# A change to a kernel

A Trainium2 kernel in Tile for eight cores. Each change is traced through the code before it is run; then its result is given, and at the end why.

## The inputs

From the reference program:

~~~python
kernel_name = 'mk_adj_ffn_d1_adj_r2_4711d5'
~~~

The reference program's inputs, by name, type and shape, before any split over the cores:

~~~text
x: bfloat16 [8, 1024, 128]
adj: bfloat16 [8, 1024, 1024]
L0_gnn_W1: bfloat16 [5, 128, 256]
L0_gnn_b1: bfloat16 [5, 256]
L0_gnn_W2: bfloat16 [5, 256, 128]
L0_gnn_b2: bfloat16 [5, 128]
L0_gnn_fusion_w: bfloat16 [5]
L0_ffn_Wr: bfloat16 [128, 8]
L0_ffn_br: bfloat16 [8]
L0_ffn_ln_g: bfloat16 [8, 128]
L0_ffn_ln_b: bfloat16 [8, 128]
L0_ffn_W1: bfloat16 [8, 128, 512]
L0_ffn_b1: bfloat16 [8, 512]
L0_ffn_W2: bfloat16 [8, 512, 128]
L0_ffn_b2: bfloat16 [8, 128]
~~~

## The kernel

This version passes the check below.

~~~python
import numpy as np
import ml_dtypes
import concourse.bass as bass
import concourse.tile as tile
from concourse import mybir
from concourse.libnrt import (
    PhysicalAddress,
    get_dma_mask_from_physical,
    logical_to_physical_core_id,
)
F32 = mybir.dt.float32
BF = mybir.dt.bfloat16
U32 = mybir.dt.uint32
ALU = mybir.AluOpType
ACT = mybir.ActivationFunctionType
AX = mybir.AxisListType
PSUM = bass.MemoryType.PSUM
GROUPS = [
    list(range(25)),
    [0, 1, 2, 3, 4, 5, 6, 7, 8],
    [0, 9, 10, 11, 12, 13, 14],
    [6, 7, 8, 12, 13, 14],
    [3, 4, 5, 9, 10, 11],
]
EPS = 1e-5
def input_shard_spec():
    eight = ("core_a", "core_b", "hbm")
    return {"x": (eight, None, None), "adj": (eight, None, None)}
def kernel(tc, ins, outs):
    nc = tc.nc
    v, s, t, g, sp = nc.vector, nc.scalar, nc.tensor, nc.gpsimd, nc.sync
    x_in = ins["x"]
    out = outs[0]
    bfc = np.zeros((128, 128), np.float32)
    bfc[:, :] = np.eye(128)
    ident_d = nc.inline_tensor(bfc.astype(ml_dtypes.bfloat16), "k_ident")
    fc = np.zeros((128, 8 + 125 + 5 + 25), np.float32)
    fc[:, 0:8] = np.arange(8)[None, :]
    cm = np.zeros((25, 5, 25), np.float32)
    rm = np.zeros((25, 5), np.float32)
    for gi, idx in enumerate(GROUPS):
        cm[:, gi, idx] = 1.0
        rm[idx, gi] = 1.0
    fc[:25, 8:133] = cm.reshape(25, 125)
    fc[:25, 133:138] = rm
    fc[:25, 138:163] = np.eye(25)
    fconst_d = nc.inline_tensor(fc, "k_fconst")
    with (
        tc.tile_pool(name="c", bufs=1) as cp,
        tc.tile_pool(name="w", bufs=2) as wp,
        tc.tile_pool(name="hp", bufs=4) as hp,
        tc.tile_pool(name="psa", bufs=2, space=PSUM) as psa,
        tc.tile_pool(name="psh", bufs=2, space=PSUM) as psh,
        tc.tile_pool(name="psy", bufs=2, space=PSUM) as psy,
    ):
        xt = cp.tile([128, 8, 128], BF, name="xt")
        sp.dma_start(out=xt[:], in_=x_in[0].rearrange("(c p) d -> p c d", p=128))
        ident = cp.tile([128, 128], BF, name="ident")
        s.dma_start(out=ident[:], in_=ident_d[:, :])
        fconst = cp.tile([128, 163], F32, name="fconst")
        s.dma_start(out=fconst[:], in_=fconst_d[:, :])
        wr = cp.tile([128, 8], BF, name="wr")
        sp.dma_start(out=wr[:], in_=ins["L0_ffn_Wr"][:, :])
        adjt = cp.tile([25, 25], BF, name="adjt")
        sp.dma_start(out=adjt[:], in_=ins["adj"][0, 0:25, 0:25])
        rows = cp.tile([26, 128], BF, name="rows")
        sp.dma_start(out=rows[0:8, :], in_=ins["L0_ffn_ln_g"][:, :])
        sp.dma_start(out=rows[8:16, :], in_=ins["L0_ffn_ln_b"][:, :])
        s.dma_start(
            out=rows[16:26, :],
            in_=ins["L0_gnn_b1"].rearrange("g (c p) -> (g c) p", p=128),
        )
        brb = cp.tile([128, 8], BF, name="brb")
        s.dma_start(out=brb[:], in_=ins["L0_ffn_br"][:].partition_broadcast(128))
        fwb = cp.tile([32, 5], BF, name="fwb")
        s.dma_start(out=fwb[:], in_=ins["L0_gnn_fusion_w"][:].partition_broadcast(32))
        w1 = cp.tile([128, 8, 512], BF, name="w1")
        w2 = cp.tile([128, 8, 4, 128], BF, name="w2")
        b1 = cp.tile([128, 8, 4], BF, name="b1")
        b2 = cp.tile([8, 128], BF, name="b2")
        gw1 = cp.tile([128, 5, 256], BF, name="gw1")
        gw2 = cp.tile([128, 5, 2, 128], BF, name="gw2")
        s2 = cp.tile([26, 5, 128], BF, name="s2")
        sp.dma_start(out=gw1[:], in_=ins["L0_gnn_W1"].rearrange("g d h -> d g h"))
        g.dma_start(out=b1[:], in_=ins["L0_ffn_b1"].rearrange("e (p c) -> p e c", c=4))
        sp.dma_start(
            out=gw2[:], in_=ins["L0_gnn_W2"].rearrange("g (c p) d -> p g c d", p=128)
        )
        g.dma_start(out=s2[25:26, :, :], in_=ins["L0_gnn_b2"][:, :].unsqueeze(0))
        g.dma_start(out=b2[:], in_=ins["L0_ffn_b2"][:, :])
        w1d = ins["L0_ffn_W1"].rearrange("e d h -> d e h")
        w2d = ins["L0_ffn_W2"].rearrange("e (p c) d -> p e c d", c=4)
        for q in range(4):
            es = slice(2 * q, 2 * q + 2)
            sp.dma_start(out=w1[:, es, :], in_=w1d[:, es, :])
            g.dma_start(out=w2[:, es, :, :], in_=w2d[:, es, :, :])
        iota8 = fconst[:, 0:8]
        nwp = cp.tile([32, 8], F32, name="nwp")
        fw32 = cp.tile([32, 5], F32, name="fw32")
        v.tensor_copy(fw32[:], fwb[:])
        v.tensor_reduce(nwp[:, 5:6], fw32[:], op=ALU.max, axis=AX.X, negate=True)
        s.activation(nwp[:, 0:5], fw32[:], ACT.Exp, bias=nwp[:, 5:6], accum_out=nwp[:, 6:7])
        v.reciprocal(nwp[:, 7:8], nwp[:, 6:7])
        nwm = cp.tile([25, 5], F32, name="nwm")
        v.scalar_tensor_tensor(
            out=nwm[:], in0=nwp[0:25, 0:5], scalar=nwp[0:25, 7:8],
            in1=fconst[0:25, 133:138], op0=ALU.mult, op1=ALU.mult,
        )
        a25 = cp.tile([25, 25], F32, name="a25")
        v.tensor_tensor(a25[:], adjt[:], fconst[0:25, 138:163], ALU.add)
        a5 = cp.tile([25, 5, 25], F32, name="a5")
        v.tensor_tensor(
            a5[:], a25[:].unsqueeze(1).to_broadcast([25, 5, 25]),
            fconst[0:25, 8:133].rearrange("p (g m) -> p g m", g=5), ALU.mult,
        )
        deg = cp.tile([25, 4, 5], F32, name="deg")
        v.tensor_reduce(deg[:, 0, :], a5[:], op=ALU.add, axis=AX.X)
        v.tensor_single_scalar(deg[:, 1, :], deg[:, 0, :], 0.0, op=ALU.is_equal)
        v.tensor_tensor(deg[:, 2, :], deg[:, 0, :], deg[:, 1, :], ALU.add)
        s.activation(deg[:, 2, :], deg[:, 2, :], ACT.Sqrt)
        v.reciprocal(deg[:, 3, :], deg[:, 2, :])
        v.tensor_scalar(deg[:, 1, :], deg[:, 1, :], -1.0, 1.0, ALU.mult, ALU.add)
        v.tensor_tensor(deg[:, 3, :], deg[:, 3, :], deg[:, 1, :], ALU.mult)
        v.tensor_tensor(deg[:, 3, :], deg[:, 3, :], fconst[0:25, 133:138], ALU.mult)
        dinv = deg[:, 3, :]
        an = cp.tile([25, 5, 25], BF, name="an")
        v.tensor_tensor(an[:], a5[:], dinv.unsqueeze(2).to_broadcast([25, 5, 25]), ALU.mult)
        pn = psa.tile([25, 5, 25], F32, name="pn", tag="a")
        for gi in range(5):
            t.matmul(pn[:, gi, :], lhsT=an[:, gi, :], rhs=ident[0:25, 0:25], start=True, stop=True)
        nt = cp.tile([26, 5, 25], BF, name="nt")
        v.memset(nt[:], 1.0)
        v.tensor_tensor(nt[0:25], pn[:], dinv.unsqueeze(2).to_broadcast([25, 5, 25]), ALU.mult)
        st = cp.tile([128, 8, 6], F32, name="st")
        mv = cp.tile([128, 8, 2], F32, name="mv")
        for c in range(8):
            v.bn_stats(st[:, c, :], xt[:, c, :])
            v.bn_aggr(mv[:, c, :], st[:, c, :])
        sd0 = cp.tile([128, 2], F32, name="sd0")
        v.tensor_scalar(sd0[:, 0:1], mv[:, 0, 1:2], 1.0, EPS, ALU.mult, ALU.add)
        s.activation(sd0[:, 0:1], sd0[:, 0:1], ACT.Sqrt)
        v.reciprocal(sd0[:, 1:2], sd0[:, 0:1])
        xg = cp.tile([25, 128], BF, name="xg")
        v.tensor_scalar(
            xg[:], xt[0:25, 0, :], mv[0:25, 0, 0:1], sd0[0:25, 1:2], ALU.subtract, ALU.mult
        )
        prow = psa.tile([128, 26], BF, name="prow", tag="a")
        t.transpose(prow[:], rows[:], ident[0:26, 0:26])
        colf = cp.tile([128, 26], F32, name="colf")
        v.tensor_copy(colf[:], prow[:])
        lbt = cp.tile([128, 8], BF, name="lbt")
        v.tensor_copy(lbt[:], prow[:, 8:16])
        pagg = psa.tile([128, 5, 25], F32, name="pagg", tag="a")
        t.matmul(pagg[:].rearrange("p g n -> p (g n)"), lhsT=xg[:],
                 rhs=nt[0:25].rearrange("p g n -> p (g n)"), start=True, stop=True)
        aggt = cp.tile([128, 5, 25], BF, name="aggt")
        v.tensor_copy(aggt[:], pagg[:])
        ph = psa.tile([128, 5, 2, 25], F32, name="ph", tag="a")
        for gi in range(5):
            for c in range(2):
                t.matmul(ph[:, gi, c, :], lhsT=gw1[:, gi, c * 128:(c + 1) * 128],
                         rhs=aggt[:, gi, :], start=True, stop=True)
        hg = cp.tile([128, 10, 25], F32, name="hg")
        v.tensor_tensor(hg[:], ph[:].rearrange("p g c n -> p (g c) n"),
                        colf[:, 16:26].unsqueeze(2).to_broadcast([128, 10, 25]), ALU.add)
        hgb = cp.tile([128, 10, 25], BF, name="hgb")
        v.tensor_single_scalar(hgb[:], hg[:], 0.0, op=ALU.max)
        for (lo, hi) in ((0, 4), (4, 5)):
            ps2 = psa.tile([25, 4, 128], F32, name="ps2", tag="a")
            for gi in range(lo, hi):
                for c in range(2):
                    t.matmul(ps2[:, gi - lo, :], lhsT=hgb[:, gi * 2 + c, :],
                             rhs=gw2[:, gi, c, :], start=(c == 0), stop=(c == 1))
            v.tensor_copy(s2[0:25, lo:hi, :], ps2[:, 0:hi - lo, :])
        og = cp.tile([25, 5, 128], F32, name="og")
        for (lo, hi) in ((0, 4), (4, 5)):
            po = psa.tile([25, 4, 128], F32, name="po", tag="a")
            for gi in range(lo, hi):
                t.matmul(po[:, gi - lo, :], lhsT=nt[:, gi, :], rhs=s2[:, gi, :], start=True, stop=True)
            for gi in range(lo, hi):
                v.tensor_scalar(og[:, gi, :], po[:, gi - lo, :], 0.0, nwm[:, gi:gi + 1], ALU.max, ALU.mult)
        fus = cp.tile([25, 128], F32, name="fus")
        v.tensor_reduce(fus[:], og[:].rearrange("p g d -> p d g"), op=ALU.add, axis=AX.X)
        x0 = cp.tile([128, 128], F32, name="x0")
        v.tensor_copy(x0[:], xt[:, 0, :])
        v.tensor_tensor(x0[0:25, :], x0[0:25, :], fus[:], ALU.add)
        x0b = cp.tile([128, 128], BF, name="x0b")
        v.tensor_copy(x0b[:], x0[:])
        v.bn_stats(st[:, 0, :], x0[:])
        v.bn_aggr(mv[:, 0, :], st[:, 0, :])
        rr = cp.tile([128, 8, 2], F32, name="rr")
        v.tensor_single_scalar(rr[:, :, 0], mv[:, :, 1], EPS, op=ALU.add)
        v.tensor_scalar(rr[:, :, 1], mv[:, :, 1], 1.0 + EPS, EPS * EPS, ALU.mult, ALU.add)
        s.activation(rr[:], rr[:], ACT.Sqrt)
        v.reciprocal(rr[:], rr[:])
        ones = cp.tile([128, 128], BF, name="ones")
        v.memset(ones[:], 1.0)
        psS = psa.tile([128, 8], F32, name="psS", tag="a")
        t.matmul(psS[:], lhsT=ones[:], rhs=wr[:], start=True, stop=True)
        sS = cp.tile([128, 8], F32, name="sS")
        v.tensor_copy(sS[:], psS[:])
        xT = cp.tile([128, 8, 128], BF, name="xT")
        xnT = cp.tile([128, 8, 128], BF, name="xnT")
        plg = psy.tile([128, 8, 8], F32, name="plg", tag="lg", bufs=1)
        for hf in (1, 0):
            pt = psa.tile([128, 4, 128], BF, name="pt", tag="a")
            pt2 = psa.tile([128, 4, 128], BF, name="pt2", tag="a")
            for k in range(4):
                c = hf * 4 + k
                src = x0b[:] if c == 0 else xt[:, c, :]
                t.transpose(pt[:, k, :], src, ident[:])
                xn = wp.tile([128, 128], BF, name="xn")
                v.tensor_scalar(xn[:], x0[:] if c == 0 else xt[:, c, :], mv[:, c, 0:1],
                                rr[:, c, 1:2], ALU.subtract, ALU.mult)
                t.transpose(pt2[:, k, :], xn[:], ident[:])
            s.copy(xT[:, hf * 4:hf * 4 + 4, :], pt[:])
            v.tensor_copy(xnT[:, hf * 4:hf * 4 + 4, :], pt2[:])
            for k in range(4):
                c = hf * 4 + k
                t.matmul(plg[:, c, :], lhsT=xT[:, c, :], rhs=wr[:], start=True, stop=True)
        z = cp.tile([128, 8, 8], F32, name="z")
        z2 = cp.tile([128, 8, 8], F32, name="z2")
        v.tensor_tensor(z2[:], mv[:, :, 0:1].to_broadcast([128, 8, 8]),
                        sS[:].unsqueeze(1).to_broadcast([128, 8, 8]), ALU.mult)
        v.tensor_tensor(z[:], plg[:], z2[:], ALU.subtract)
        v.tensor_tensor(z[:], z[:], rr[:, :, 0:1].to_broadcast([128, 8, 8]), ALU.mult)
        v.tensor_tensor(z[:], z[:], brb[:].unsqueeze(1).to_broadcast([128, 8, 8]), ALU.add)
        mx = cp.tile([128, 8, 8], F32, name="mx")
        mi = cp.tile([128, 8, 8], U32, name="mi")
        for c in range(8):
            v.max_with_indices(mx[:, c, :], mi[:, c, :], z[:, c, :])
        dl = cp.tile([128, 8], F32, name="dl")
        wt = cp.tile([128, 2, 8], F32, name="wt")
        v.tensor_tensor(dl[:], mx[:, :, 0], mx[:, :, 1], ALU.subtract)
        s.activation(dl[:], dl[:], ACT.Tanh, scale=0.5)
        v.tensor_scalar(wt[:, 0, :], dl[:], 0.5, 0.5, ALU.mult, ALU.add)
        v.tensor_scalar(wt[:, 1, :], dl[:], -0.5, 0.5, ALU.mult, ALU.add)
        we = cp.tile([128, 8, 8], F32, name="we")
        oh = cp.tile([128, 8, 8], F32, name="oh")
        i8b = iota8.unsqueeze(1).to_broadcast([128, 8, 8])
        v.tensor_tensor(we[:], i8b, mi[:, :, 0:1].to_broadcast([128, 8, 8]), ALU.is_equal)
        v.tensor_tensor(we[:], we[:], wt[:, 0, :].unsqueeze(2).to_broadcast([128, 8, 8]), ALU.mult)
        v.tensor_tensor(oh[:], i8b, mi[:, :, 1:2].to_broadcast([128, 8, 8]), ALU.is_equal)
        v.tensor_tensor(oh[:], oh[:], wt[:, 1, :].unsqueeze(2).to_broadcast([128, 8, 8]), ALU.mult)
        v.tensor_tensor(we[:], we[:], oh[:], ALU.add)
        web = cp.tile([128, 8, 8], BF, name="web")
        v.tensor_copy(web[:], we[:])
        w1g = cp.tile([128, 8, 512], BF, name="w1g")
        pb = psy.tile([128, 8, 4], F32, name="pb", tag="pb", bufs=1)
        w1v = w1[:].rearrange("p e (m c) -> p e c m", c=4)
        w1gv = w1g[:].rearrange("p e (m c) -> p e c m", c=4)
        b1f = cp.tile([128, 8, 4], F32, name="b1f")
        for e in range(8):
            g.tensor_scalar(w1g[:, e, :], w1[:, e, :], colf[:, e:e + 1], None, ALU.mult)
            for hc in range(4):
                t.matmul(pb[:, e, hc:hc + 1], lhsT=w1v[:, e, hc, :], rhs=lbt[:, e:e + 1],
                         start=True, stop=True)
            v.tensor_tensor(b1f[:, e, :], pb[:, e, :], b1[:, e, :], ALU.add)
        acc = cp.tile([128, 8, 128], F32, name="acc")
        wT = cp.tile([8, 8, 128], BF, name="wT")
        for hf in (1, 0):
            pw = psa.tile([8, 4, 128], BF, name="pw", tag="a")
            for k in range(4):
                t.transpose(pw[:, k, :], web[:, hf * 4 + k, :], ident[:])
            v.tensor_copy(wT[:, hf * 4:hf * 4 + 4, :], pw[:])
            pi = psa.tile([128, 4, 128], F32, name="pi", tag="a")
            for k in range(4):
                t.matmul(pi[:, k, :], lhsT=wT[:, hf * 4 + k, :], rhs=b2[:], start=True, stop=True)
            lo = hf * 4
            if hf == 0:
                v.tensor_tensor(acc[:, 0, :], pi[:, 0, :], x0[:], ALU.add)
                v.tensor_tensor(acc[:, 1:4, :], pi[:, 1:4, :], xt[:, 1:4, :], ALU.add)
            else:
                v.tensor_tensor(acc[:, 4:8, :], pi[:], xt[:, 4:8, :], ALU.add)
        ob = cp.tile([128, 8, 128], BF, name="ob")
        rcv = cp.tile([128, 8, 8, 128], BF, name="rcv")
        for hf in (1, 0):
            lo = hf * 4
            for e in range(8):
                hT = hp.tile([128, 4, 512], BF, name="hT")
                for hc in range(4):
                    p1 = psh.tile([128, 512], F32, name="p1")
                    t.matmul(p1[:], lhsT=w1gv[:, e, hc, :],
                             rhs=xnT[:, lo:lo + 4, :].rearrange("p c n -> p (c n)"), start=True, stop=True)
                    s.activation(hT[:, hc, :], p1[:], ACT.Gelu, bias=b1f[:, e, hc:hc + 1])
                y = psy.tile([128, 4, 128], F32, name="y")
                for k in range(4):
                    for hc in range(4):
                        t.matmul(y[:, k, :], lhsT=hT[:, hc, k * 128:(k + 1) * 128],
                                 rhs=w2[:, e, hc, :], start=(hc == 0), stop=(hc == 3))
                for k in range(4):
                    c = lo + k
                    v.scalar_tensor_tensor(
                        out=ob[:, c, :] if e == 7 else acc[:, c, :], in0=y[:, k, :],
                        scalar=we[:, c, e:e + 1], in1=acc[:, c, :], op0=ALU.mult, op1=ALU.add)
        with tc.collective(replica_groups=[list(range(8))], shared_outs=[rcv[:]], sems=2) as cc:
            for arm in tc.SwitchCoreId([mybir.EngineType.Pool], n=128):
                r = arm.logical % 8
                node = arm.node_id_4
                root = logical_to_physical_core_id(arm.logical - r, node, trn_type="TRN2")
                me = arm.pa.phys
                if r == 0:
                    cc.wait_entry_barrier(synchronizes=[rcv[:]])
                    tot = 0
                    for rr_ in range(1, 8):
                        o = logical_to_physical_core_id(arm.logical + rr_, node, trn_type="TRN2")
                        tot += bin(get_dma_mask_from_physical(o, root)).count("1")
                    for hf in (1, 0):
                        cc.wait_inc(cc.sems[hf], tot, acquire=[rcv[:]])
                    g.dma_start(
                        out=out[1:8].rearrange("r (c p) d -> p r c d", p=128), in_=rcv[:, 1:8])
                    g.dma_start(
                        out=out[0].rearrange("(c p) d -> p c d", p=128), in_=ob[:])
                else:
                    pa = PhysicalAddress.from_phys(root, node_id=node)
                    mask = get_dma_mask_from_physical(me, root)
                    for hf in (1, 0):
                        cc.remote_dma(
                            rcv[:, r, hf * 4:hf * 4 + 4, :], ob[:, hf * 4:hf * 4 + 4, :],
                            remote_sem=cc.sems[hf], pid=pa.pnc, routing_id=pa.rid,
                            dma_engine_mask=mask)
~~~

## The check

Each version is built for the chip and then run in the instruction-level simulator with its race detector on. The run must end, and the outputs must be finite and agree with the reference within bounds. A version can fail by a data race, a semaphore race, a deadlock, NaN or inf, wrong values, a read of memory that it has not written, or a refusal by the build. The simulator fills memory that was never written with NaN and refuses most reads of bytes that still belong to an earlier tile. Tile gives a tile its slot at its first write; tiles of one tag take their slots in the order in which the code first writes them, while other ready work may be reordered; a deadlock over slots is found when the kernel is built.

## Change 1, to the kernel above

~~~diff
--- before.py
+++ after.py
@@ -11,10 +11,12 @@
 F32 = mybir.dt.float32
 BF = mybir.dt.bfloat16
 U32 = mybir.dt.uint32
+I32 = mybir.dt.int32
 ALU = mybir.AluOpType
 ACT = mybir.ActivationFunctionType
 AX = mybir.AxisListType
 PSUM = bass.MemoryType.PSUM
+ENG = mybir.EngineType
 GROUPS = [
     list(range(25)),
     [0, 1, 2, 3, 4, 5, 6, 7, 8],
@@ -23,18 +25,30 @@
     [3, 4, 5, 9, 10, 11],
 ]
 EPS = 1e-5
+CAP = 64
+CAP1 = 64
 def input_shard_spec():
     eight = ("core_a", "core_b", "hbm")
     return {"x": (eight, None, None), "adj": (eight, None, None)}
 def kernel(tc, ins, outs):
     nc = tc.nc
     v, s, t, g, sp = nc.vector, nc.scalar, nc.tensor, nc.gpsimd, nc.sync
+    bf = ml_dtypes.bfloat16
     x_in = ins["x"]
     out = outs[0]
-    bfc = np.zeros((128, 128), np.float32)
-    bfc[:, :] = np.eye(128)
-    ident_d = nc.inline_tensor(bfc.astype(ml_dtypes.bfloat16), "k_ident")
-    fc = np.zeros((128, 8 + 125 + 5 + 25), np.float32)
+    cb_np = np.zeros((128, 640), np.float32)
+    cb_np[:, 0:128] = np.eye(128)
+    cb_np[:, 128:256] = np.triu(np.ones((128, 128)))
+    cm_ = np.eye(128)
+    cm_[127, 0:127] = -1.0
+    cb_np[:, 256:384] = cm_
+    for n in range(25):
+        cb_np[n, 384 + (n % 2) * 128 + n // 2] = 1.0
+    cb_d = nc.inline_tensor(cb_np.astype(bf), "k_cb")
+    io_np = np.zeros((128, CAP, 8), np.float32)
+    io_np[:, :, :] = (np.arange(CAP) + 1 + CAP1 - CAP)[None, :, None]
+    io_d = nc.inline_tensor(io_np.reshape(128, CAP * 8).astype(bf), "k_io")
+    fc = np.zeros((128, 163), np.float32)
     fc[:, 0:8] = np.arange(8)[None, :]
     cm = np.zeros((25, 5, 25), np.float32)
     rm = np.zeros((25, 5), np.float32)
@@ -44,72 +58,252 @@
     fc[:25, 8:133] = cm.reshape(25, 125)
     fc[:25, 133:138] = rm
     fc[:25, 138:163] = np.eye(25)
-    fconst_d = nc.inline_tensor(fc, "k_fconst")
+    fc_d = nc.inline_tensor(fc, "k_fc")
     with (
         tc.tile_pool(name="c", bufs=1) as cp,
         tc.tile_pool(name="w", bufs=2) as wp,
         tc.tile_pool(name="hp", bufs=4) as hp,
-        tc.tile_pool(name="psa", bufs=2, space=PSUM) as psa,
-        tc.tile_pool(name="psh", bufs=2, space=PSUM) as psh,
+        tc.tile_pool(name="ps1", bufs=3, space=PSUM) as ps1,
         tc.tile_pool(name="psy", bufs=2, space=PSUM) as psy,
+        tc.tile_pool(name="psm", bufs=3, space=PSUM) as psm,
     ):
         xt = cp.tile([128, 8, 128], BF, name="xt")
-        sp.dma_start(out=xt[:], in_=x_in[0].rearrange("(c p) d -> p c d", p=128))
-        ident = cp.tile([128, 128], BF, name="ident")
-        s.dma_start(out=ident[:], in_=ident_d[:, :])
+        xv = x_in[0].rearrange("(g p k) d -> p g k d", p=128, k=2)
+        xt4 = xt[:].rearrange("p (g k) d -> p g k d", k=2)
+        cb = cp.tile([128, 640], BF, name="cb")
+        io = cp.tile([128, CAP, 8], BF, name="io")
         fconst = cp.tile([128, 163], F32, name="fconst")
-        s.dma_start(out=fconst[:], in_=fconst_d[:, :])
         wr = cp.tile([128, 8], BF, name="wr")
-        sp.dma_start(out=wr[:], in_=ins["L0_ffn_Wr"][:, :])
-        adjt = cp.tile([25, 25], BF, name="adjt")
-        sp.dma_start(out=adjt[:], in_=ins["adj"][0, 0:25, 0:25])
+        brb = cp.tile([128, 8], BF, name="brb")
         rows = cp.tile([26, 128], BF, name="rows")
-        sp.dma_start(out=rows[0:8, :], in_=ins["L0_ffn_ln_g"][:, :])
-        sp.dma_start(out=rows[8:16, :], in_=ins["L0_ffn_ln_b"][:, :])
-        s.dma_start(
-            out=rows[16:26, :],
-            in_=ins["L0_gnn_b1"].rearrange("g (c p) -> (g c) p", p=128),
-        )
-        brb = cp.tile([128, 8], BF, name="brb")
-        s.dma_start(out=brb[:], in_=ins["L0_ffn_br"][:].partition_broadcast(128))
-        fwb = cp.tile([32, 5], BF, name="fwb")
-        s.dma_start(out=fwb[:], in_=ins["L0_gnn_fusion_w"][:].partition_broadcast(32))
         w1 = cp.tile([128, 8, 512], BF, name="w1")
         w2 = cp.tile([128, 8, 4, 128], BF, name="w2")
-        b1 = cp.tile([128, 8, 4], BF, name="b1")
-        b2 = cp.tile([8, 128], BF, name="b2")
+        b1r = cp.tile([128, 512], BF, name="b1r")
+        b2b = cp.tile([128, 8, 128], BF, name="b2b")
         gw1 = cp.tile([128, 5, 256], BF, name="gw1")
         gw2 = cp.tile([128, 5, 2, 128], BF, name="gw2")
         s2 = cp.tile([26, 5, 128], BF, name="s2")
-        sp.dma_start(out=gw1[:], in_=ins["L0_gnn_W1"].rearrange("g d h -> d g h"))
-        g.dma_start(out=b1[:], in_=ins["L0_ffn_b1"].rearrange("e (p c) -> p e c", c=4))
-        sp.dma_start(
-            out=gw2[:], in_=ins["L0_gnn_W2"].rearrange("g (c p) d -> p g c d", p=128)
-        )
-        g.dma_start(out=s2[25:26, :, :], in_=ins["L0_gnn_b2"][:, :].unsqueeze(0))
-        g.dma_start(out=b2[:], in_=ins["L0_ffn_b2"][:, :])
+        adjt = cp.tile([25, 25], BF, name="adjt")
+        fwb = cp.tile([32, 5], BF, name="fwb")
+        x25 = cp.tile([25, 128], BF, name="x25")
+        ones = cp.tile([128, 128], BF, name="ones")
+        ef = cp.tile([128, 8, 128], BF, name="ef")
         w1d = ins["L0_ffn_W1"].rearrange("e d h -> d e h")
         w2d = ins["L0_ffn_W2"].rearrange("e (p c) d -> p e c d", c=4)
-        for q in range(4):
-            es = slice(2 * q, 2 * q + 2)
-            sp.dma_start(out=w1[:, es, :], in_=w1d[:, es, :])
-            g.dma_start(out=w2[:, es, :, :], in_=w2d[:, es, :, :])
+        v.memset(ones[:], 1.0)
+        v.memset(b1r[:], 0.0)
+        v.memset(ef[:], 0.0)
+        sp.dma_start(out=xt4[:, 3], in_=xv[:, 3])
+        s.dma_start(out=cb[:], in_=cb_d[:, :])
+        sp.dma_start(out=xt4[:, 0:3], in_=xv[:, 0:3])
+        sp.dma_start(out=wr[:], in_=ins["L0_ffn_Wr"][:, :])
+        s.dma_start(out=brb[:], in_=ins["L0_ffn_br"][:].partition_broadcast(128))
+        sp.dma_start(out=rows[0:8, :], in_=ins["L0_ffn_ln_g"][:, :])
+        sp.dma_start(out=rows[8:16, :], in_=ins["L0_ffn_ln_b"][:, :])
+        s.dma_start(out=rows[16:26, :], in_=ins["L0_gnn_b1"].rearrange("g (c p) -> (g c) p", p=128))
+        s.dma_start(out=fconst[:], in_=fc_d[:, :])
+        g.dma_start(out=fwb[:], in_=ins["L0_gnn_fusion_w"][:].partition_broadcast(32))
+        g.dma_start(out=b1r[0:8, :], in_=ins["L0_ffn_b1"][:, :])
+        sp.dma_start(out=w1[:, 0:2], in_=w1d[:, 0:2])
+        s.dma_start(out=io[:].rearrange("p c e -> p (c e)"), in_=io_d[:, :])
+        g.dma_start(out=x25[:], in_=x_in[0, 0:25, :])
+        g.dma_start(out=adjt[:], in_=ins["adj"][0, 0:25, 0:25])
+        sp.dma_start(out=w1[:, 2:5], in_=w1d[:, 2:5])
+        sp.dma_start(out=w2[:, 0:4], in_=w2d[:, 0:4])
+        sp.dma_start(out=w1[:, 5:8], in_=w1d[:, 5:8])
+        g.dma_start(out=b2b[:], in_=ins["L0_ffn_b2"][:, :].partition_broadcast(128))
+        sp.dma_start(out=w2[:, 4:8], in_=w2d[:, 4:8])
+        g.dma_start(out=gw1[:], in_=ins["L0_gnn_W1"].rearrange("g d h -> d g h"))
+        g.dma_start(out=gw2[:], in_=ins["L0_gnn_W2"].rearrange("g (c p) d -> p g c d", p=128))
+        g.dma_start(out=s2[25:26, :, :], in_=ins["L0_gnn_b2"][:, :].unsqueeze(0))
+        ident = cb[:, 0:128]
+        tri = cb[:, 128:256]
+        cmat = cb[:, 256:384]
         iota8 = fconst[:, 0:8]
         nwp = cp.tile([32, 8], F32, name="nwp")
         fw32 = cp.tile([32, 5], F32, name="fw32")
+        nwm = cp.tile([25, 5], F32, name="nwm")
+        psS = psm.tile([128, 8], F32, name="psS", tag="m")
+        t.matmul(psS[:], lhsT=ones[:], rhs=wr[:], start=True, stop=True)
+        wrc = cp.tile([128, 8], F32, name="wrc")
+        wrh = cp.tile([128, 2, 8], BF, name="wrh")
+        v.scalar_tensor_tensor(out=wrc[:], in0=psS[:], scalar=-1.0 / 128, in1=wr[:], op0=ALU.mult, op1=ALU.add)
+        v.tensor_copy(wrh[:, 0, :], wrc[:])
+        v.tensor_tensor(wrh[:, 1, :], wrc[:], wrh[:, 0, :], ALU.subtract)
+        xn = cp.tile([128, 8, 128], BF, name="xn")
+        v.memset(xn[:, :, 127:128], 1.0)
+        x0 = cp.tile([128, 2, 128], F32, name="x0")
+        x0b = cp.tile([128, 2, 128], BF, name="x0b")
+        sel = cp.tile([128, 8, 8], BF, name="sel")
+        posm = cp.tile([128, 8, 8], BF, name="posm")
+        wv = cp.tile([128, 8, 8], BF, name="wv")
+        ob = [cp.tile([128, 2, 128], BF, name=f"ob{i}") for i in range(4)]
+        stats = {}
+        def full(c):
+            return x0[:, c, :] if c < 2 else xt[:, c, :]
+        def norms(c0, n):
+            cs = range(c0, c0 + n)
+            st = cp.tile([128, n, 6], F32, name=f"st{c0}")
+            mv = cp.tile([128, n, 2], F32, name=f"mv{c0}")
+            rr = cp.tile([128, n, 2], F32, name=f"rr{c0}")
+            for c in cs:
+                v.bn_stats(st[:, c - c0, :], full(c))
+            for c in cs:
+                v.bn_aggr(mv[:, c - c0, :], st[:, c - c0, :])
+            v.tensor_single_scalar(rr[:, :, 0], mv[:, :, 1], EPS, op=ALU.add)
+            v.tensor_scalar(rr[:, :, 1], mv[:, :, 1], 1.0 + EPS, EPS * EPS, ALU.mult, ALU.add)
+            if c0 == 0:
+                g.tensor_single_scalar(rr[:], rr[:], -0.5, op=ALU.pow)
+            else:
+                s.activation(rr[:], rr[:], ACT.Sqrt)
+                v.reciprocal(rr[:], rr[:])
+            stats[c0] = (mv, rr)
+        def route(c0, n):
+            def src(c):
+                return x0b[:, c, :] if c < 2 else xt[:, c, :]
+            cs = range(c0, c0 + n)
+            pt = psm.tile([128, n, 128], BF, name="pt", tag="m")
+            for c in cs:
+                t.transpose(pt[:, c - c0, :], src(c), ident)
+            xT = wp.tile([128, n, 128], BF, name=f"xT{n}", tag=f"xT{n}")
+            s.copy(xT[:], pt[:])
+            plg = psm.tile([128, n, 8], F32, name="plg", tag="m")
+            for c in cs:
+                for h in range(2):
+                    t.matmul(plg[:, c - c0, :], lhsT=xT[:, c - c0, :], rhs=wrh[:, h, :],
+                             start=(h == 0), stop=(h == 1))
+            mv, rr = stats[c0]
+            z = wp.tile([128, n, 8], F32, name=f"z{n}", tag=f"z{n}")
+            v.tensor_tensor(z[:], plg[:], rr[:, :, 0:1].to_broadcast([128, n, 8]), ALU.mult)
+            v.tensor_tensor(z[:], z[:], brb[:].unsqueeze(1).to_broadcast([128, n, 8]), ALU.add)
+            mx = wp.tile([128, n, 8], F32, name=f"mx{n}", tag=f"mx{n}")
+            mi = wp.tile([128, n, 8], U32, name=f"mi{n}", tag=f"mi{n}")
+            for i in range(n):
+                v.max_with_indices(mx[:, i, :], mi[:, i, :], z[:, i, :])
+            oh = wp.tile([128, n, 2, 8], BF, name=f"oh{n}", tag=f"oh{n}")
+            v.tensor_tensor(oh[:], iota8.unsqueeze(1).unsqueeze(1).to_broadcast([128, n, 2, 8]),
+                            mi[:, :, 0:2].unsqueeze(3).to_broadcast([128, n, 2, 8]), ALU.is_equal)
+            se = sel[:, c0:c0 + n, :]
+            v.tensor_tensor(se, oh[:, :, 0, :], oh[:, :, 1, :], ALU.add)
+            pr = psm.tile([128, n, 8], F32, name="pr", tag="m")
+            t.matmul(pr[:].rearrange("p c e -> p (c e)"), lhsT=tri,
+                     rhs=se.rearrange("p c e -> p (c e)"), start=True, stop=True)
+            v.tensor_tensor(posm[:, c0:c0 + n, :], pr[:], se, ALU.mult)
+            for c in cs:
+                v.tensor_scalar(xn[:, c, 0:127], full(c)[:, 0:127], mv[:, c - c0, 0:1],
+                                rr[:, c - c0, 1:2], ALU.subtract, ALU.mult)
+            dl = wp.tile([128, n], F32, name=f"dl{n}", tag=f"dl{n}")
+            ww = wp.tile([128, n, 2], F32, name=f"ww{n}", tag=f"ww{n}")
+            g.tensor_tensor(dl[:], mx[:, :, 0], mx[:, :, 1], ALU.subtract)
+            s.activation(dl[:], dl[:], ACT.Tanh, scale=0.5)
+            g.tensor_scalar(ww[:, :, 0], dl[:], 0.5, 0.5, ALU.mult, ALU.add)
+            g.tensor_scalar(ww[:, :, 1], dl[:], -0.5, 0.5, ALU.mult, ALU.add)
+            wo = wp.tile([128, n, 2, 8], F32, name=f"wo{n}", tag=f"wo{n}")
+            g.tensor_tensor(wo[:], oh[:], ww[:].unsqueeze(3).to_broadcast([128, n, 2, 8]), ALU.mult)
+            g.tensor_tensor(wv[:, c0:c0 + n, :], wo[:, :, 0, :], wo[:, :, 1, :], ALU.add)
+        def dispatch(gi, pos, pre=""):
+            xe = wp.tile([128, 8, 2, CAP], BF, name="xe", tag=pre + "xe", bufs=1 if pre else 3)
+            ptp = psm.tile([128, 8, 128], BF, name="ptp", tag="m")
+            pT = wp.tile([128, 8, 128], BF, name="pT", tag=pre + "pT", bufs=1 if pre else 3)
+            pws = []
+            for k in range(2):
+                c = gi * 2 + k
+                P = wp.tile([128, CAP, 8], BF, name="P", tag="P", bufs=4)
+                v.tensor_tensor(P[:], io[:], pos[:, c, :].unsqueeze(1).to_broadcast([128, CAP, 8]),
+                                ALU.is_equal)
+                pg = psm.tile([128, CAP, 8], F32, name="pg", tag="m")
+                t.matmul(pg[:].rearrange("p c e -> p (c e)"), lhsT=xn[:, c, :],
+                         rhs=P[:].rearrange("p c e -> p (c e)"), start=True, stop=True)
+                s.copy(xe[:, :, k, :], pg[:].rearrange("p c e -> p e c"))
+                Pw = wp.tile([128, CAP, 8], BF, name="Pw", tag="Pw", bufs=4)
+                g.tensor_tensor(Pw[:], P[:], wv[:, c, :].unsqueeze(1).to_broadcast([128, CAP, 8]),
+                                ALU.mult)
+                pws.append(Pw)
+            for e in range(8):
+                for k in range(2):
+                    t.transpose(ptp[k * 64:(k + 1) * 64, e, :], pws[k][:, :, e], ident)
+            v.tensor_copy(pT[:], ptp[:])
+            return xe, pT
+        def experts(gi, xe, pT):
+            ysb = wp.tile([128, 8, 128], BF, name="ysb", tag="ysb")
+            hts = {}
+            ycur = [None]
+            def st1(e):
+                p1 = ps1.tile([128, 4, 128], F32, name="p1")
+                for hc in range(4):
+                    t.matmul(p1[:, hc, :], lhsT=w1gv[:, e, hc, :],
+                             rhs=xe[:, e, :, :].rearrange("p k c -> p (k c)"), start=True, stop=True)
+                hT = hp.tile([128, 4, 128], BF, name="hT")
+                s.activation(hT[:], p1[:], ACT.Gelu)
+                hts[e] = hT
+            def st2(e):
+                if e % 4 == 0:
+                    ycur[0] = psy.tile([128, 4, 128], F32, name="y")
+                y = ycur[0]
+                for hc in range(4):
+                    t.matmul(y[:, e % 4, :], lhsT=hts[e][:, hc, :], rhs=w2[:, e, hc, :],
+                             start=(hc == 0), stop=(hc == 3))
+                if e % 4 == 3:
+                    v.tensor_tensor(ysb[:, e - 3:e + 1, :], y[:], b2b[:, e - 3:e + 1, :], ALU.add)
+            st1(0)
+            st1(1)
+            for e in range(8):
+                if e + 2 < 8:
+                    st1(e + 2)
+                st2(e)
+            co = [psm.tile([128, 128], F32, name="co", tag="m") for _ in range(2)]
+            for e in range(8):
+                for k in range(2):
+                    t.matmul(co[k][:], lhsT=pT[k * 64:(k + 1) * 64, e, :],
+                             rhs=ysb[k * 64:(k + 1) * 64, e, :], start=(e == 0), stop=(e == 7))
+            return co
+        def finish(gi, co):
+            for k in range(2):
+                c = gi * 2 + k
+                res = x0[:, c, :] if gi == 0 else xt[:, c, :]
+                v.tensor_tensor(ob[gi][:, k, :], co[k][:], res, ALU.add)
+        norms(6, 2)
+        norms(2, 4)
+        route(6, 2)
+        prow = psm.tile([128, 26], BF, name="prow", tag="m")
+        t.transpose(prow[:], rows[:], ident[0:26, 0:26])
+        colf = cp.tile([128, 26], F32, name="colf")
+        v.tensor_copy(colf[:], prow[:])
+        v.tensor_copy(ef[:, :, 127], cb[:, 0:8])
+        mf = cp.tile([128, 8, 128], BF, name="mf")
+        w1g = cp.tile([128, 8, 512], BF, name="w1g")
+        w1gv = w1g[:].rearrange("p e (m c) -> p e c m", c=4)
+        def fold(es):
+            for e in es:
+                v.tensor_scalar(mf[:, e, 0:127], cmat[:, 0:127], colf[:, e:e + 1], None, ALU.mult)
+                v.tensor_copy(mf[:, e, 127:128], colf[:, 8 + e:9 + e])
+                pf = ps1.tile([128, 512], F32, name="pf", tag="p1")
+                t.matmul(pf[:], lhsT=mf[:, e, :], rhs=w1[:, e, :], start=True, stop=False)
+                t.matmul(pf[:], lhsT=ef[:, e, :], rhs=b1r[:], start=False, stop=True)
+                s.copy(w1g[:, e, :], pf[:])
+        fold(range(0, 4))
+        d3 = dispatch(3, posm)
+        fold(range(4, 8))
+        route(2, 4)
+        d2 = dispatch(2, posm)
+        c3 = experts(3, *d3)
+        finish(3, c3)
         v.tensor_copy(fw32[:], fwb[:])
         v.tensor_reduce(nwp[:, 5:6], fw32[:], op=ALU.max, axis=AX.X, negate=True)
-        s.activation(nwp[:, 0:5], fw32[:], ACT.Exp, bias=nwp[:, 5:6], accum_out=nwp[:, 6:7])
+        v.memset(nwp[:, 0:5], float(np.e))
+        v.tensor_scalar(fw32[:], fw32[:], nwp[:, 5:6], None, ALU.add)
+        g.tensor_tensor(nwp[:, 0:5], nwp[:, 0:5], fw32[:], ALU.pow)
+        v.tensor_reduce(nwp[:, 6:7], nwp[:, 0:5], op=ALU.add, axis=AX.X)
         v.reciprocal(nwp[:, 7:8], nwp[:, 6:7])
-        nwm = cp.tile([25, 5], F32, name="nwm")
         v.scalar_tensor_tensor(
             out=nwm[:], in0=nwp[0:25, 0:5], scalar=nwp[0:25, 7:8],
             in1=fconst[0:25, 133:138], op0=ALU.mult, op1=ALU.mult,
         )
+        rmask = fconst[0:25, 133:138]
         a25 = cp.tile([25, 25], F32, name="a25")
-        v.tensor_tensor(a25[:], adjt[:], fconst[0:25, 138:163], ALU.add)
+        g.tensor_tensor(a25[:], adjt[:], fconst[0:25, 138:163], ALU.add)
         a5 = cp.tile([25, 5, 25], F32, name="a5")
-        v.tensor_tensor(
+        g.tensor_tensor(
             a5[:], a25[:].unsqueeze(1).to_broadcast([25, 5, 25]),
             fconst[0:25, 8:133].rearrange("p (g m) -> p g m", g=5), ALU.mult,
         )
@@ -117,45 +311,32 @@
         v.tensor_reduce(deg[:, 0, :], a5[:], op=ALU.add, axis=AX.X)
         v.tensor_single_scalar(deg[:, 1, :], deg[:, 0, :], 0.0, op=ALU.is_equal)
         v.tensor_tensor(deg[:, 2, :], deg[:, 0, :], deg[:, 1, :], ALU.add)
-        s.activation(deg[:, 2, :], deg[:, 2, :], ACT.Sqrt)
-        v.reciprocal(deg[:, 3, :], deg[:, 2, :])
+        g.tensor_single_scalar(deg[:, 3, :], deg[:, 2, :], -0.5, op=ALU.pow)
         v.tensor_scalar(deg[:, 1, :], deg[:, 1, :], -1.0, 1.0, ALU.mult, ALU.add)
         v.tensor_tensor(deg[:, 3, :], deg[:, 3, :], deg[:, 1, :], ALU.mult)
-        v.tensor_tensor(deg[:, 3, :], deg[:, 3, :], fconst[0:25, 133:138], ALU.mult)
+        v.tensor_tensor(deg[:, 3, :], deg[:, 3, :], rmask, ALU.mult)
         dinv = deg[:, 3, :]
         an = cp.tile([25, 5, 25], BF, name="an")
-        v.tensor_tensor(an[:], a5[:], dinv.unsqueeze(2).to_broadcast([25, 5, 25]), ALU.mult)
-        pn = psa.tile([25, 5, 25], F32, name="pn", tag="a")
+        g.tensor_tensor(an[:], a5[:], dinv.unsqueeze(2).to_broadcast([25, 5, 25]), ALU.mult)
+        pn = psm.tile([25, 5, 25], F32, name="pn", tag="m")
         for gi in range(5):
             t.matmul(pn[:, gi, :], lhsT=an[:, gi, :], rhs=ident[0:25, 0:25], start=True, stop=True)
         nt = cp.tile([26, 5, 25], BF, name="nt")
         v.memset(nt[:], 1.0)
         v.tensor_tensor(nt[0:25], pn[:], dinv.unsqueeze(2).to_broadcast([25, 5, 25]), ALU.mult)
-        st = cp.tile([128, 8, 6], F32, name="st")
-        mv = cp.tile([128, 8, 2], F32, name="mv")
-        for c in range(8):
-            v.bn_stats(st[:, c, :], xt[:, c, :])
-            v.bn_aggr(mv[:, c, :], st[:, c, :])
-        sd0 = cp.tile([128, 2], F32, name="sd0")
-        v.tensor_scalar(sd0[:, 0:1], mv[:, 0, 1:2], 1.0, EPS, ALU.mult, ALU.add)
-        s.activation(sd0[:, 0:1], sd0[:, 0:1], ACT.Sqrt)
-        v.reciprocal(sd0[:, 1:2], sd0[:, 0:1])
+        st25 = cp.tile([25, 8], F32, name="st25")
+        mv25 = cp.tile([25, 4], F32, name="mv25")
+        v.bn_stats(st25[:, 0:6], x25[:])
+        v.bn_aggr(mv25[:, 0:2], st25[:, 0:6])
+        g.tensor_scalar(mv25[:, 2:3], mv25[:, 1:2], EPS, -0.5, ALU.add, ALU.pow)
         xg = cp.tile([25, 128], BF, name="xg")
-        v.tensor_scalar(
-            xg[:], xt[0:25, 0, :], mv[0:25, 0, 0:1], sd0[0:25, 1:2], ALU.subtract, ALU.mult
-        )
-        prow = psa.tile([128, 26], BF, name="prow", tag="a")
-        t.transpose(prow[:], rows[:], ident[0:26, 0:26])
-        colf = cp.tile([128, 26], F32, name="colf")
-        v.tensor_copy(colf[:], prow[:])
-        lbt = cp.tile([128, 8], BF, name="lbt")
-        v.tensor_copy(lbt[:], prow[:, 8:16])
-        pagg = psa.tile([128, 5, 25], F32, name="pagg", tag="a")
+        v.tensor_scalar(xg[:], x25[:], mv25[:, 0:1], mv25[:, 2:3], ALU.subtract, ALU.mult)
+        pagg = psm.tile([128, 5, 25], F32, name="pagg", tag="m")
         t.matmul(pagg[:].rearrange("p g n -> p (g n)"), lhsT=xg[:],
                  rhs=nt[0:25].rearrange("p g n -> p (g n)"), start=True, stop=True)
         aggt = cp.tile([128, 5, 25], BF, name="aggt")
-        v.tensor_copy(aggt[:], pagg[:])
-        ph = psa.tile([128, 5, 2, 25], F32, name="ph", tag="a")
+        s.copy(aggt[:], pagg[:])
+        ph = psm.tile([128, 5, 2, 25], F32, name="ph", tag="m")
         for gi in range(5):
             for c in range(2):
                 t.matmul(ph[:, gi, c, :], lhsT=gw1[:, gi, c * 128:(c + 1) * 128],
@@ -166,135 +347,57 @@
         hgb = cp.tile([128, 10, 25], BF, name="hgb")
         v.tensor_single_scalar(hgb[:], hg[:], 0.0, op=ALU.max)
         for (lo, hi) in ((0, 4), (4, 5)):
-            ps2 = psa.tile([25, 4, 128], F32, name="ps2", tag="a")
+            ps2 = psm.tile([25, 4, 128], F32, name="ps2", tag="m")
             for gi in range(lo, hi):
                 for c in range(2):
                     t.matmul(ps2[:, gi - lo, :], lhsT=hgb[:, gi * 2 + c, :],
                              rhs=gw2[:, gi, c, :], start=(c == 0), stop=(c == 1))
-            v.tensor_copy(s2[0:25, lo:hi, :], ps2[:, 0:hi - lo, :])
-        og = cp.tile([25, 5, 128], F32, name="og")
+            s.copy(s2[0:25, lo:hi, :], ps2[:, 0:hi - lo, :])
+        og = cp.tile([25, 5, 128], BF, name="og")
         for (lo, hi) in ((0, 4), (4, 5)):
-            po = psa.tile([25, 4, 128], F32, name="po", tag="a")
+            po = psm.tile([25, 4, 128], F32, name="po", tag="m")
             for gi in range(lo, hi):
                 t.matmul(po[:, gi - lo, :], lhsT=nt[:, gi, :], rhs=s2[:, gi, :], start=True, stop=True)
-            for gi in range(lo, hi):
-                v.tensor_scalar(og[:, gi, :], po[:, gi - lo, :], 0.0, nwm[:, gi:gi + 1], ALU.max, ALU.mult)
-        fus = cp.tile([25, 128], F32, name="fus")
-        v.tensor_reduce(fus[:], og[:].rearrange("p g d -> p d g"), op=ALU.add, axis=AX.X)
-        x0 = cp.tile([128, 128], F32, name="x0")
-        v.tensor_copy(x0[:], xt[:, 0, :])
-        v.tensor_tensor(x0[0:25, :], x0[0:25, :], fus[:], ALU.add)
-        x0b = cp.tile([128, 128], BF, name="x0b")
-        v.tensor_copy(x0b[:], x0[:])
-        v.bn_stats(st[:, 0, :], x0[:])
-        v.bn_aggr(mv[:, 0, :], st[:, 0, :])
-        rr = cp.tile([128, 8, 2], F32, name="rr")
-        v.tensor_single_scalar(rr[:, :, 0], mv[:, :, 1], EPS, op=ALU.add)
-        v.tensor_scalar(rr[:, :, 1], mv[:, :, 1], 1.0 + EPS, EPS * EPS, ALU.mult, ALU.add)
-        s.activation(rr[:], rr[:], ACT.Sqrt)
-        v.reciprocal(rr[:], rr[:])
-        ones = cp.tile([128, 128], BF, name="ones")
-        v.memset(ones[:], 1.0)
-        psS = psa.tile([128, 8], F32, name="psS", tag="a")
-        t.matmul(psS[:], lhsT=ones[:], rhs=wr[:], start=True, stop=True)
-        sS = cp.tile([128, 8], F32, name="sS")
-        v.tensor_copy(sS[:], psS[:])
-        xT = cp.tile([128, 8, 128], BF, name="xT")
-        xnT = cp.tile([128, 8, 128], BF, name="xnT")
-        plg = psy.tile([128, 8, 8], F32, name="plg", tag="lg", bufs=1)
-        for hf in (1, 0):
-            pt = psa.tile([128, 4, 128], BF, name="pt", tag="a")
-            pt2 = psa.tile([128, 4, 128], BF, name="pt2", tag="a")
-            for k in range(4):
-                c = hf * 4 + k
-                src = x0b[:] if c == 0 else xt[:, c, :]
-                t.transpose(pt[:, k, :], src, ident[:])
-                xn = wp.tile([128, 128], BF, name="xn")
-                v.tensor_scalar(xn[:], x0[:] if c == 0 else xt[:, c, :], mv[:, c, 0:1],
-                                rr[:, c, 1:2], ALU.subtract, ALU.mult)
-                t.transpose(pt2[:, k, :], xn[:], ident[:])
-            s.copy(xT[:, hf * 4:hf * 4 + 4, :], pt[:])
-            v.tensor_copy(xnT[:, hf * 4:hf * 4 + 4, :], pt2[:])
-            for k in range(4):
-                c = hf * 4 + k
-                t.matmul(plg[:, c, :], lhsT=xT[:, c, :], rhs=wr[:], start=True, stop=True)
-        z = cp.tile([128, 8, 8], F32, name="z")
-        z2 = cp.tile([128, 8, 8], F32, name="z2")
-        v.tensor_tensor(z2[:], mv[:, :, 0:1].to_broadcast([128, 8, 8]),
-                        sS[:].unsqueeze(1).to_broadcast([128, 8, 8]), ALU.mult)
-        v.tensor_tensor(z[:], plg[:], z2[:], ALU.subtract)
-        v.tensor_tensor(z[:], z[:], rr[:, :, 0:1].to_broadcast([128, 8, 8]), ALU.mult)
-        v.tensor_tensor(z[:], z[:], brb[:].unsqueeze(1).to_broadcast([128, 8, 8]), ALU.add)
-        mx = cp.tile([128, 8, 8], F32, name="mx")
-        mi = cp.tile([128, 8, 8], U32, name="mi")
-        for c in range(8):
-            v.max_with_indices(mx[:, c, :], mi[:, c, :], z[:, c, :])
-        dl = cp.tile([128, 8], F32, name="dl")
-        wt = cp.tile([128, 2, 8], F32, name="wt")
-        v.tensor_tensor(dl[:], mx[:, :, 0], mx[:, :, 1], ALU.subtract)
-        s.activation(dl[:], dl[:], ACT.Tanh, scale=0.5)
-        v.tensor_scalar(wt[:, 0, :], dl[:], 0.5, 0.5, ALU.mult, ALU.add)
-        v.tensor_scalar(wt[:, 1, :], dl[:], -0.5, 0.5, ALU.mult, ALU.add)
-        we = cp.tile([128, 8, 8], F32, name="we")
-        oh = cp.tile([128, 8, 8], F32, name="oh")
-        i8b = iota8.unsqueeze(1).to_broadcast([128, 8, 8])
-        v.tensor_tensor(we[:], i8b, mi[:, :, 0:1].to_broadcast([128, 8, 8]), ALU.is_equal)
-        v.tensor_tensor(we[:], we[:], wt[:, 0, :].unsqueeze(2).to_broadcast([128, 8, 8]), ALU.mult)
-        v.tensor_tensor(oh[:], i8b, mi[:, :, 1:2].to_broadcast([128, 8, 8]), ALU.is_equal)
-        v.tensor_tensor(oh[:], oh[:], wt[:, 1, :].unsqueeze(2).to_broadcast([128, 8, 8]), ALU.mult)
-        v.tensor_tensor(we[:], we[:], oh[:], ALU.add)
-        web = cp.tile([128, 8, 8], BF, name="web")
-        v.tensor_copy(web[:], we[:])
-        w1g = cp.tile([128, 8, 512], BF, name="w1g")
-        pb = psy.tile([128, 8, 4], F32, name="pb", tag="pb", bufs=1)
-        w1v = w1[:].rearrange("p e (m c) -> p e c m", c=4)
-        w1gv = w1g[:].rearrange("p e (m c) -> p e c m", c=4)
-        b1f = cp.tile([128, 8, 4], F32, name="b1f")
-        for e in range(8):
-            g.tensor_scalar(w1g[:, e, :], w1[:, e, :], colf[:, e:e + 1], None, ALU.mult)
-            for hc in range(4):
-                t.matmul(pb[:, e, hc:hc + 1], lhsT=w1v[:, e, hc, :], rhs=lbt[:, e:e + 1],
-                         start=True, stop=True)
-            v.tensor_tensor(b1f[:, e, :], pb[:, e, :], b1[:, e, :], ALU.add)
-        acc = cp.tile([128, 8, 128], F32, name="acc")
-        wT = cp.tile([8, 8, 128], BF, name="wT")
-        for hf in (1, 0):
-            pw = psa.tile([8, 4, 128], BF, name="pw", tag="a")
-            for k in range(4):
-                t.transpose(pw[:, k, :], web[:, hf * 4 + k, :], ident[:])
-            v.tensor_copy(wT[:, hf * 4:hf * 4 + 4, :], pw[:])
-            pi = psa.tile([128, 4, 128], F32, name="pi", tag="a")
-            for k in range(4):
-                t.matmul(pi[:, k, :], lhsT=wT[:, hf * 4 + k, :], rhs=b2[:], start=True, stop=True)
-            lo = hf * 4
-            if hf == 0:
-                v.tensor_tensor(acc[:, 0, :], pi[:, 0, :], x0[:], ALU.add)
-                v.tensor_tensor(acc[:, 1:4, :], pi[:, 1:4, :], xt[:, 1:4, :], ALU.add)
-            else:
-                v.tensor_tensor(acc[:, 4:8, :], pi[:], xt[:, 4:8, :], ALU.add)
-        ob = cp.tile([128, 8, 128], BF, name="ob")
-        rcv = cp.tile([128, 8, 8, 128], BF, name="rcv")
-        for hf in (1, 0):
-            lo = hf * 4
-            for e in range(8):
-                hT = hp.tile([128, 4, 512], BF, name="hT")
-                for hc in range(4):
-                    p1 = psh.tile([128, 512], F32, name="p1")
-                    t.matmul(p1[:], lhsT=w1gv[:, e, hc, :],
-                             rhs=xnT[:, lo:lo + 4, :].rearrange("p c n -> p (c n)"), start=True, stop=True)
-                    s.activation(hT[:, hc, :], p1[:], ACT.Gelu, bias=b1f[:, e, hc:hc + 1])
-                y = psy.tile([128, 4, 128], F32, name="y")
-                for k in range(4):
-                    for hc in range(4):
-                        t.matmul(y[:, k, :], lhsT=hT[:, hc, k * 128:(k + 1) * 128],
-                                 rhs=w2[:, e, hc, :], start=(hc == 0), stop=(hc == 3))
-                for k in range(4):
-                    c = lo + k
-                    v.scalar_tensor_tensor(
-                        out=ob[:, c, :] if e == 7 else acc[:, c, :], in0=y[:, k, :],
-                        scalar=we[:, c, e:e + 1], in1=acc[:, c, :], op0=ALU.mult, op1=ALU.add)
-        with tc.collective(replica_groups=[list(range(8))], shared_outs=[rcv[:]], sems=2) as cc:
-            for arm in tc.SwitchCoreId([mybir.EngineType.Pool], n=128):
+            v.scalar_tensor_tensor(
+                out=og[:, lo:hi, :], in0=po[:, 0:hi - lo, :], scalar=0.0,
+                in1=nwm[:, lo:hi].unsqueeze(2).to_broadcast([25, hi - lo, 128]),
+                op0=ALU.max, op1=ALU.mult)
+        pfu = psm.tile([128, 2, 128], F32, name="pfu", tag="m")
+        for k in range(2):
+            for gi in range(5):
+                t.matmul(pfu[:, k, :], lhsT=cb[0:25, 384 + k * 128:512 + k * 128],
+                         rhs=og[:, gi, :], start=(gi == 0), stop=(gi == 4))
+        v.tensor_tensor(x0[:], pfu[:], xt[:, 0:2, :], ALU.add)
+        s.copy(x0b[:], x0[:])
+        d1 = dispatch(1, posm)
+        c2 = experts(2, *d2)
+        finish(2, c2)
+        norms(0, 2)
+        route(0, 2)
+        d0 = dispatch(0, posm)
+        ptot = psm.tile([128, 64], F32, name="ptot", tag="m")
+        t.matmul(ptot[:], lhsT=ones[:], rhs=sel[:].rearrange("p c e -> p (c e)"), start=True, stop=True)
+        cnt = cp.tile([128, 2], I32, name="cnt")
+        v.tensor_reduce(cnt[:, 0:1], ptot[:], op=ALU.max, axis=AX.X)
+        c1 = experts(1, *d1)
+        finish(1, c1)
+        big = nc.values_load(cnt[0:1, 0:1], engines=(ENG.PE, ENG.Activation, ENG.DVE, ENG.Pool),
+                             min_val=0, max_val=128)
+        with tc.If(big > CAP1, preferred_fallthrough_block=False):
+            posf = cp.tile([128, 8, 8], BF, name="posf")
+            v.tensor_single_scalar(posf[:], posm[:], float(-CAP), op=ALU.add)
+            for gi in range(4):
+                co = experts(gi, *dispatch(gi, posf, "f"))
+                dst = x0 if gi == 0 else ob[gi]
+                for k in range(2):
+                    v.tensor_tensor(dst[:, k, :], co[k][:], dst[:, k, :], ALU.add)
+        c0 = experts(0, *d0)
+        finish(0, c0)
+        for gi in (3, 2, 1, 0):
+            sp.dma_start(out=out[0].rearrange("(g p k) d -> p g k d", p=128, k=2)[:, gi], in_=ob[gi][:])
+        rcv = cp.tile([128, 8, 4, 2, 128], BF, name="rcv")
+        with tc.collective(replica_groups=[list(range(8))], shared_outs=[rcv[:]], sems=4) as cc:
+            for arm in tc.SwitchCoreId([ENG.Pool], n=128):
                 r = arm.logical % 8
                 node = arm.node_id_4
                 root = logical_to_physical_core_id(arm.logical - r, node, trn_type="TRN2")
@@ -302,20 +405,19 @@
                 if r == 0:
                     cc.wait_entry_barrier(synchronizes=[rcv[:]])
                     tot = 0
-                    for rr_ in range(1, 8):
-                        o = logical_to_physical_core_id(arm.logical + rr_, node, trn_type="TRN2")
+                    for q in range(1, 8):
+                        o = logical_to_physical_core_id(arm.logical + q, node, trn_type="TRN2")
                         tot += bin(get_dma_mask_from_physical(o, root)).count("1")
-                    for hf in (1, 0):
-                        cc.wait_inc(cc.sems[hf], tot, acquire=[rcv[:]])
-                    g.dma_start(
-                        out=out[1:8].rearrange("r (c p) d -> p r c d", p=128), in_=rcv[:, 1:8])
-                    g.dma_start(
-                        out=out[0].rearrange("(c p) d -> p c d", p=128), in_=ob[:])
+                    for gi in (3, 2, 1, 0):
+                        cc.wait_inc(cc.sems[gi], tot, acquire=[rcv[:, :, gi]])
+                        g.dma_start(
+                            out=out[1:8].rearrange("r (g p k) d -> p g r (k d)", p=128, k=2)[:, gi],
+                            in_=rcv[:, 1:8, gi].rearrange("p r k d -> p r (k d)"))
                 else:
                     pa = PhysicalAddress.from_phys(root, node_id=node)
                     mask = get_dma_mask_from_physical(me, root)
-                    for hf in (1, 0):
+                    for gi in (3, 2, 1, 0):
                         cc.remote_dma(
-                            rcv[:, r, hf * 4:hf * 4 + 4, :], ob[:, hf * 4:hf * 4 + 4, :],
-                            remote_sem=cc.sems[hf], pid=pa.pnc, routing_id=pa.rid,
+                            rcv[:, r, gi], ob[gi][:],
+                            remote_sem=cc.sems[gi], pid=pa.pnc, routing_id=pa.rid,
                             dma_engine_mask=mask)
~~~

### Trace

1. Hunks in order.
   - Constants become `cb` (identity, triangle, centring matrix, row scatter), `io` and `fc`.
   - Pools become `ps1` 3, `psy` 2, `psm` 3.
   - `xt` takes row order (g p k), and the loads are reissued.
   - The router uses centred weights `wrh`.
   - GNN powers and small products move to GpSimd, and `og` becomes BF.
   - `pfu` scatters the GNN rows; a count feeds `tc.If` for overflow.
   - Output leaves per group through four semaphores.

2. PSUM space. `p1` and `pf` are 512 fp32, one bank, sharing tag `p1`: 3 banks. `y` takes 2 and tag `m` takes 3, so 8 of 8. All fit.

3. Can tag `m` lock? `route` writes `pt`, `plg`, `pr` in turn, each followed by its reader. In `dispatch`, `ptp` is created first but written after both `pg` tiles, whose copies to `xe` do not need it. `experts` holds two `co` tiles, and `finish` follows at once. At most three are needed together, and each release depends on earlier-coded work. No cycle.

4. SBUF slots. `xe` and `pT` have 3 buffers. The order is d3, d2, experts 3, d1, experts 2, d0, experts 1, the If, experts 0. d0 is the fourth and takes d3's slot after experts 3. `hT` has 4: `st1(e + 2)` runs before `st2(e)`, so e, e+1, e+2 are live. The If uses its own tags `fxe` and `fpT` with one buffer, each used up before the next group. In `norms`, `mv6` and `mv2` are live together; their names differ (`name=f"mv{c0}"`) and they have no common explicit tag. A shared slot would hold back `mv2` until `route(6, 2)` had read `mv6`, but the distinct names separate them.

5. Token order. `"(g p k) d -> p g k d"` puts row 256g+2p+k at chunk 2g+k, partition p. GNN row n must land at chunk n%2, partition n//2. `cb_np[n, 384 + (n % 2) * 128 + n // 2]` does so, and the slice for k=1 is 512:640, inside 640. The outputs use the same rearrangement, and `x25` loads rows 0 to 24 directly.

6. Router. `psS` broadcasts column sums; `wrc = wr - psS/128` removes the mean term, so the old `z2` subtraction is not missing. `wrh` keeps high and low bf16 parts, accumulated h=0 with start and h=1 with stop. Chunks are sequential, so a start clearing the bank's bits meets no open group.

7. Positions. `triu` as lhsT sums k ≤ m, an inclusive count of 1 to 128, exact in bf16. Multiplied by `se`, unselected entries are 0 and never match `io` values 1 to 64. In the If, subtracting 64 maps 65..128 to 1..64 and leaves all others at or below 0. No token is handled twice.

8. LN folding. Does dropping feature 127 lose data? Normalised rows sum to zero, so x127 is minus the other sum. `cm_[127, 0:127] = -1` scaled by `colf` gives g[j]W[j] − g[127]W[127]. Column 127 of `mf` is ln_b, and `ef[:, e, 127]` is the e-th unit vector, which picks `b1r[e]`. `xn[:, :, 127:128]` is 1, so bias arrives only for filled slots. Rows 8 to 127 of `b1r` were zeroed, so no NaN enters that matmul. Rounding of 127 bf16 terms adds a small error of bf16 scale.

9. Dispatch and combine. `pg` is [feature, cap·8], copied to xe[f, e, k, cap]. `w1gv` uses h = 4m+c, as `w2` does. Slots 64k..64k+63 become y partitions; `ptp[k * 64:(k + 1) * 64, e, :]` holds Pw transposed with unit-step rows of 128, even and aligned. The combine reads both operands at partition 64k. The two row tiles write `co[0]` and `co[1]`. The Trainium skill's PSUM page says different row tiles must not write one bank at once; two live tiles have separate banks. Empty slots give y = b2 but carry weight zero.

10. Operand legality. Each Vector op has at most one PSUM tensor. `oh` uses partition plus three free dims. `pow` on GpSimd and a max reduction into I32 are new forms; the Trainium skill does not say that either is refused. The count is an integer up to 128 and a max adds nothing, so the I32 output is exact.

11. Unwritten bytes. For (4,5), `ps2` and `po` are read at 0:1 only. `s2` row 25 comes by DMA. `sel` is complete after routes 6..7, 2..5, 0..1, before `ptot`. `cnt` column 1 is never read. `nwp[:, 0:5]` is set to e before the power. A zero degree becomes 1 before `pow`.

12. The If. `big` is loaded on PE, Activation, DVE and Pool, exactly the engines its body uses; no DMA is inside. `ob[1..3]` are finished before it. Group 0 adds into `x0`, which `finish(0, c0)` reads later. Every consumer of `ob` follows it.

13. Collective. `rcv` is [128, 8, 4, 2, 128] with its own slot. Each semaphore gi gets one transfer from each of seven cores, and the root waits for `tot`, the mask bits summed over them. It acquires `rcv[:, :, gi]` and reads only `rcv[:, 1:8, gi]`. The entry barrier still names all of `rcv`. The `out[0]` stores moved to every core's SP queue before the collective; root stores rows 0, later stores cover 1:8, so they are disjoint on the root. Whether non-root `out` is private is not printed; no printed line makes it shared. `(k d)` merges contiguously on both sides.

14. Weighing. The riskiest access is the row-tiled combine into `co`, closed by separate tiles per k. Slot cycles, bank count, the overflow branch and semaphore totals all close. What remains open is the builder's acceptance of GpSimd `pow` and the partial-engine If, then accuracy from feature 127. None becomes a fault on the printed lines, so a pass is forecast.

Verdict before the run: it passes the check (chance of passing: 75 in 100).

### Result

The version was refused by the build.

~~~text
AssertionError: tensor_scalar on nc.gpsimd: op0=pow and op1=bypass must each be one of bypass, add, subtract, mult, max, min, is_equal, is_gt, is_ge, is_le, is_lt, the Pool engine's TENSOR_SCALAR op set (neuron-cc: NCC_IXCG966 "Instruction engine check failed (Pool)"; a bit-vector op pair is a Vector-engine-only form there, NCC_IBIR766). not_equal and the bit-vector ops run on nc.vector.tensor_scalar; divide, pow, mod and abs_max on neither engine's tensor_scalar
~~~

## Trying a fix

The message refuses a `tensor_scalar` on `nc.gpsimd` with op0=pow and op1=bypass, because the Pool engine's TENSOR_SCALAR set has no pow. Two added lines have that form: `g.tensor_single_scalar(deg[:, 3, :], ...)` and, in `norms` for `c0 == 0`, `g.tensor_single_scalar(rr[:], rr[:], -0.5, op=ALU.pow)`. In code order `deg` comes first, so it is the likely trigger. The `mv25` line has the same slip as op1. The message bars pow from the Vector engine's tensor_scalar too, so changing engine is no cure. A repair must supply x to the power -0.5 without that instruction. A tile filled with -0.5 as second operand of `g.tensor_tensor`, the form `nwp` already uses, keeps the powers on GpSimd; Sqrt and reciprocal would undo that move.

~~~diff
--- before.py
+++ after.py
@@ -93,4 +93,6 @@
         v.memset(ones[:], 1.0)
         v.memset(b1r[:], 0.0)
+        mhalf = cp.tile([128, 8], F32, name="mhalf")
+        v.memset(mhalf[:], -0.5)
         v.memset(ef[:], 0.0)
         sp.dma_start(out=xt4[:, 3], in_=xv[:, 3])
@@ -154,5 +156,5 @@
             v.tensor_scalar(rr[:, :, 1], mv[:, :, 1], 1.0 + EPS, EPS * EPS, ALU.mult, ALU.add)
             if c0 == 0:
-                g.tensor_single_scalar(rr[:], rr[:], -0.5, op=ALU.pow)
+                g.tensor_tensor(rr[:], rr[:], mhalf[:, 0:2 * n].rearrange("p (c k) -> p c k", k=2), ALU.pow)
             else:
                 s.activation(rr[:], rr[:], ACT.Sqrt)
@@ -312,5 +314,5 @@
         v.tensor_single_scalar(deg[:, 1, :], deg[:, 0, :], 0.0, op=ALU.is_equal)
         v.tensor_tensor(deg[:, 2, :], deg[:, 0, :], deg[:, 1, :], ALU.add)
-        g.tensor_single_scalar(deg[:, 3, :], deg[:, 2, :], -0.5, op=ALU.pow)
+        g.tensor_tensor(deg[:, 3, :], deg[:, 2, :], mhalf[0:25, 0:5], ALU.pow)
         v.tensor_scalar(deg[:, 1, :], deg[:, 1, :], -1.0, 1.0, ALU.mult, ALU.add)
         v.tensor_tensor(deg[:, 3, :], deg[:, 3, :], deg[:, 1, :], ALU.mult)
@@ -329,5 +331,6 @@
         v.bn_stats(st25[:, 0:6], x25[:])
         v.bn_aggr(mv25[:, 0:2], st25[:, 0:6])
-        g.tensor_scalar(mv25[:, 2:3], mv25[:, 1:2], EPS, -0.5, ALU.add, ALU.pow)
+        g.tensor_single_scalar(mv25[:, 2:3], mv25[:, 1:2], EPS, op=ALU.add)
+        g.tensor_tensor(mv25[:, 2:3], mv25[:, 2:3], mhalf[0:25, 0:1], ALU.pow)
         xg = cp.tile([25, 128], BF, name="xg")
         v.tensor_scalar(xg[:], x25[:], mv25[:, 0:1], mv25[:, 2:3], ALU.subtract, ALU.mult)
~~~

No tensor_scalar carries pow any more; the three powers take [128, 2, 2], [25, 5] and [25, 1] slices of `mhalf`, written once before them, at 32 bytes per partition. All bases are positive. The main risk is that the build also refuses pow in a Pool tensor_tensor, which the unchanged `nwp` line needs as well. The build stopped early enough that the `tc.If` and the collective may still hide a fault. A pass is more likely than not. Chance of passing: 66 in 100.

The patched version passed the check.

The run confirms the second-operand tile form for `rr`, `deg` and `mv25` together; neither the single hunks nor which line was refused was tested, and nothing was run on a chip. For the check the patch cures the fault. It gives up the fused add and power for `mv25` and adds one tile. "All bases are positive" is, for `deg`, a guess about `adj` values that no printed line fixes. No other place needs mending.

## Why change 1 failed

The rule comes from the message: the operation set of an instruction form on an engine decides, for op0 and op1 alike, and a tensor_scalar with an immediate exponent is a different instruction from a tensor_tensor with an exponent tile. Before the change no line used `pow`: `s.activation(..., ACT.Sqrt)` followed by `v.reciprocal` gave these values, so no operation outside the set was asked of GpSimd.

On a chip. The build refuses this version, so no program exists and nothing reaches a chip.

The trace in hindsight. Step 10 went wrong. It listed `rr`, `deg` and `mv25`, checked that they lie in SBUF, called the power a new form and let it through because it knew of no refusal. That treats the absence of a known rule as permission. It also put all GpSimd `pow` uses together, although the code prints two instruction forms: tensor_scalar with an immediate -0.5, and tensor_tensor for `nwp`. The removed Sqrt-plus-reciprocal lines marked the spot. Step 14 named "the builder's acceptance of GpSimd `pow`" as open, yet forecast a pass.

Step 3 stands: it gives the order of `ptp` after both `pg` tiles, and the patched version, which has the same PSUM pool lines, was built without a deadlock.

Step 9 leaves the row-tile writes resting on separate tiles, which holds. The run showed no second fault.

To carry over. When a change gives an engine a power or other unusual ALU op, check the op against the op set of that exact instruction form on that engine, op0 and op1 alike: by the message `pow` is in neither Pool's nor the Vector engine's tensor_scalar, while this repair's Pool tensor_tensor form passed the check.
